# Tail steps moved onto idle score banks, last residual moved to VectorE, warm-up fill simplified

A Trainium2 kernel in raw Bass, reviewed for correctness before it was run.

## The reference

~~~python
import numpy as np
import jax
import jax.numpy as jnp
def _softmax(x, axis=-1):
    return jax.nn.softmax(x, axis=axis)
def _gelu(x):
    return jax.nn.gelu(x, approximate=True)
def _silu(x):
    return jax.nn.silu(x)
def _sigmoid(x):
    return jax.nn.sigmoid(x)
def _layernorm(x, axis=-1, eps=1e-05):
    m = jnp.mean(x, axis=axis, keepdims=True)
    v = jnp.var(x, axis=axis, keepdims=True)
    return (x - m) / jnp.sqrt(v + eps)
def _scatter_add(tgt, idx, src, axis=0):
    return tgt.at[idx].add(src)
def _segment_sum(src, seg, n):
    return jax.ops.segment_sum(src, seg, n)
kernel_name = 'mk_adaln_d1_jaxref_r8_1b7f66'
def setup_inputs(seed: int=0):
    np.random.seed(seed)
    _w = jnp.asarray
    def _L0_attn_setup():
        import jax, jax.numpy as jnp
        import numpy as np
        B, T, C = (2, 256, 128)
        DIM, H = (128, 16)
        HD = DIM // H
        key = jax.random.key(seed)
        ks = jax.random.split(key, 6)
        s_in = 1.0 / np.sqrt(C)
        s_proj = 1.0 / np.sqrt(DIM)
        return {'x': jax.random.normal(ks[0], (B, T, C), dtype=jnp.float32), 'Wqkv': jax.random.normal(ks[1], (C, 3 * DIM), dtype=jnp.float32) * s_in, 'bqkv': jnp.zeros((3 * DIM,), dtype=jnp.float32), 'r_sigma': jnp.float32(0.1), 'Wproj': jax.random.normal(ks[2], (DIM, C), dtype=jnp.float32) * s_proj, 'bproj': jnp.zeros((C,), dtype=jnp.float32)}
    _L0_attn_in = _L0_attn_setup()
    def _L0_ffn_setup():
        import jax, jax.numpy as jnp
        import numpy as np
        B, T, D_IN, D_OUT = (4, 256, 128, 128)
        N_EXPERTS, N_ACTIVE = (8, 2)
        key = jax.random.key(seed)
        k1, k2, k3, k4, k5 = jax.random.split(key, 5)
        s_in = 1.0 / np.sqrt(D_IN)
        x = jax.random.normal(k1, (B, T, D_IN), dtype=jnp.float32)
        w_router = jax.random.uniform(k2, (N_EXPERTS, D_IN), jnp.float32, -s_in, s_in)
        b_router = jax.random.uniform(k3, (N_EXPERTS,), jnp.float32, -s_in, s_in)
        w_experts = jax.random.uniform(k4, (N_EXPERTS, D_OUT, D_IN), jnp.float32, -s_in, s_in)
        b_experts = jax.random.uniform(k5, (N_EXPERTS, D_OUT), jnp.float32, -s_in, s_in)
        return {'x': x, 'w_router': w_router, 'b_router': b_router, 'w_experts': w_experts, 'b_experts': b_experts}
    _L0_ffn_in = _L0_ffn_setup()
    _L0_c = _w((lambda *s: np.random.randn(*s).astype(np.float32) * 0.05)(16, 128))
    _L0_wmod = _w((lambda *s: np.random.randn(*s).astype(np.float32) * 0.05)(128, 6 * 128) * 128 ** (-0.5))
    _d = {'L0_attn_x': _L0_attn_in['x'], 'L0_attn_Wqkv': _L0_attn_in['Wqkv'], 'L0_attn_bqkv': _L0_attn_in['bqkv'], 'L0_attn_r_sigma': _L0_attn_in['r_sigma'], 'L0_attn_Wproj': _L0_attn_in['Wproj'], 'L0_attn_bproj': _L0_attn_in['bproj'], 'L0_ffn_w_router': _L0_ffn_in['w_router'], 'L0_ffn_b_router': _L0_ffn_in['b_router'], 'L0_ffn_w_experts': _L0_ffn_in['w_experts'], 'L0_ffn_b_experts': _L0_ffn_in['b_experts'], 'L0_c': _L0_c, 'L0_wmod': _L0_wmod}
    _x0 = _d['L0_attn_x']
    _d['L0_attn_x'] = jax.random.normal(jax.random.fold_in(jax.random.key(seed), 1), (16, 256, 128), dtype=_x0.dtype)
    del _x0
    return _d
def reference(L0_attn_x, L0_attn_Wqkv, L0_attn_bqkv, L0_attn_r_sigma, L0_attn_Wproj, L0_attn_bproj, L0_ffn_w_router, L0_ffn_b_router, L0_ffn_w_experts, L0_ffn_b_experts, L0_c, L0_wmod):
    def _L0_attn_ref(x, Wqkv, bqkv, r_sigma, Wproj, bproj):
        import jax, jax.numpy as jnp
        import numpy as np
        B, T, C = (2, 256, 128)
        DIM, H = (128, 16)
        HD = DIM // H
        b, t, c = x.shape
        qkv = x @ Wqkv + bqkv
        qkv = qkv.reshape(b, t, 3, H, HD).transpose(2, 0, 3, 1, 4)
        q, k, v = (qkv[0], qkv[1], qkv[2])
        qn = jnp.sum(q * q, axis=-1)
        kn = jnp.sum(k * k, axis=-1)
        dot = jnp.einsum('bhid,bhjd->bhij', k, q)
        dist2 = kn[..., :, None] + qn[..., None, :] - 2.0 * dot
        Kmat = jnp.exp(-dist2 * r_sigma)
        out = jnp.einsum('bhij,bhjd->bhid', Kmat, v)
        out = out.transpose(0, 2, 1, 3).reshape(b, t, DIM)
        return out @ Wproj + bproj
    def _L0_ffn_ref(x, w_router, b_router, w_experts, b_experts):
        import jax, jax.numpy as jnp
        import numpy as np
        B, T, D_IN, D_OUT = (4, 256, 128, 128)
        N_EXPERTS, N_ACTIVE = (8, 2)
        gamma = jax.nn.softmax(jnp.einsum('btd,ed->bte', x, w_router) + b_router, axis=-1)
        _, expert_ids = jax.lax.top_k(gamma, N_ACTIVE)
        mask = (expert_ids[..., None] == jnp.arange(N_EXPERTS)).any(axis=-2)
        y_all = jnp.einsum('btd,eod->bteo', x, w_experts) + b_experts
        y = jnp.einsum('bte,bteo->bto', mask.astype(x.dtype), y_all)
        return y
    x = L0_attn_x
    mod = (_silu(L0_c) @ L0_wmod).reshape(L0_c.shape[0], 6, 1, -1)
    sa, ca, ga, sb, cb, gb = (mod[:, 0], mod[:, 1], mod[:, 2], mod[:, 3], mod[:, 4], mod[:, 5])
    ga = (2 * (ga >= 0) - 1) * jnp.maximum(jnp.abs(ga), 0.25)
    gb = (2 * (gb >= 0) - 1) * jnp.maximum(jnp.abs(gb), 0.25)
    h = _layernorm(x, axis=-1) * (1 + ca) + sa
    x = x + ga * _L0_attn_ref(h, L0_attn_Wqkv, L0_attn_bqkv, L0_attn_r_sigma, L0_attn_Wproj, L0_attn_bproj)
    h = _layernorm(x, axis=-1) * (1 + cb) + sb
    x = x + gb * _L0_ffn_ref(h, L0_ffn_w_router, L0_ffn_b_router, L0_ffn_w_experts, L0_ffn_b_experts)
    return x
_drawn_inputs = setup_inputs
def setup_inputs(seed=0):
    import zlib
    import numpy as np
    out = dict(_drawn_inputs(seed))
    spreads = {'L0_attn_bqkv': (0.0, 0.1), 'L0_attn_bproj': (0.0, 0.614)}
    factors = {'L0_ffn_b_experts': 8.0}
    for name, (base, spread) in spreads.items():
        noise = np.random.default_rng([zlib.crc32(name.encode()), seed]).standard_normal(out[name].shape)
        drawn = base * np.exp(spread * noise) if base else spread * noise
        out[name] = jnp.asarray(drawn.astype(out[name].dtype))
    for name, factor in factors.items():
        out[name] = (out[name] * factor).astype(out[name].dtype)
    return out
~~~

## The kernel before

This version passed the check below.

Parts that the change does not touch are left out, as marked.

~~~python
from contextlib import ExitStack
import concourse.bass as bass
from concourse import mybir
F32 = mybir.dt.float32
F32R = mybir.dt.float32r
U32 = mybir.dt.uint32
ALU = mybir.AluOpType
ACT = mybir.ActivationFunctionType
AX = mybir.AxisListType
LN_EPS = 1e-5
GATE_MIN = 0.25
WARM = 8
FILL = (3,0,2,2,3)
LOOK = 5
def adaln_block(nc, x, w_qkv, b_qkv, sigma, w_proj, b_proj, w_router, b_router, w_experts, b_experts, cond, w_mod, out):
    NB, T, C = x.shape
    P = 128
    NT = T // P
    NE = w_router.shape[0]
    HD = 8
    H = C // HD
    R = 4
    G = H // R
    ROWS = P // R
    VBLK = 160
    NC = 4
    EC = NE // NC
    RB = 3 * C + NE
    U = 4
    STEPS = NE * NT
    NP = 4
    NQKV = 3 * C
    NW = NE * C + NE
    xv = x.rearrange("b (p t) c -> b p (t c)", t=NT)
    ov = out.rearrange("b (p t) c -> b p (t c)", t=NT)
    cb_dram = nc.dram_tensor("cb_rows", [NB, NQKV], F32).ap()
    rb_dram = nc.dram_tensor("rb_rows", [NB, RB], F32).ap()
    fb_dram = nc.dram_tensor("fb_rows", [NB, 2, NE * C], F32).ap()
    with ExitStack() as ctx:
        def sb(name, shape, dt=F32):
            return ctx.enter_context(nc.sbuf_tensor(name, shape, dt))
        def sem(name):
            return ctx.enter_context(nc.semaphore(name))
        scores = ctx.enter_context(nc.psum_tensor("scores", [P, R, NT * T], F32))
        att_ps = ctx.enter_context(nc.psum_tensor("att_ps", [P, 512], F32))
        work = [ctx.enter_context(nc.psum_tensor(f"work{i}", [P, 512], F32)) for i in range(3)]
# ... lines 47 to 221 left out
        NQ = 3 * HD
# ... lines 223 to 229 left out
        def has(b):
            return not isinstance(b, int) or 0 <= b < NB
        def steps(eng, step):
            for k in range(-2, U):
                step(k, k % 2)
            with eng.Fori(1, NB // U - 1, 1) as i:
                for u in range(U):
                    step(U * i + u, u % 2)
            for k in range(NB - U, NB + 3):
                step(k, k % 2)
        def wait_apart(eng, semaphore, value):
            eng.wait_ge(ident_ok, 1)
            eng.wait_ge(semaphore, value)
        def col(t, b):
            return t[:, bass.ds(b, 1)]
        @block.sync
        def _(sp):
            sp.dma_start(c_sb[:, 0, :], cond).then_inc(ld_c, 16)
            sp.dma_start(w_mod_sb[:, :], w_mod).then_inc(ld_mod, 16)
            sp.dma_start(x_all[:, 0:2, :], xv[0:2].rearrange("b p n -> p b n")).then_inc(ld_x0, 16)
            sp.dma_start(wqkv_sb[:, :], w_qkv).then_inc(ld_qkv, 16)
            sp.dma_start(we_sb[:, :, :], w_experts.rearrange("e o d -> o e d")).then_inc(ld_we, 16)
# ... lines 252 to 260 left out
            sp.dma_start(cb_all[:, 0:1, :], cb_dram[0:1].partition_broadcast(P)).then_inc(ld_cb0, 16)
            sp.dma_start(x_all[:, 2:LOOK, :], xv[2:LOOK].rearrange("b p n -> p b n")).then_inc(ld_x1, 16)
            sp.dma_start(cb_all[:, 1:LOOK, :], cb_dram[1:LOOK].partition_broadcast(P)).then_inc(ld_cb1, 16)
            for r in range(R):
# ... lines 265 to 275 left out
            sp.wait_ge(st_rb, 16)
            sp.dma_start(rb_all[:, 0:LOOK, :], rb_dram[0:LOOK].partition_broadcast(P)).then_inc(ld_rb, 16)
            def load(n):
                sp.dma_start(x_all[:, n, :], xv[n]).then_inc(rows_in, 16)
                sp.dma_start(cb_all[:, n, :], cb_dram[n].partition_broadcast(P)).then_inc(rows_in, 16)
                sp.dma_start(rb_all[:, n, :], rb_dram[n].partition_broadcast(P)).then_inc(rows_in, 16)
            def store(b):
                sp.wait_ge(res_ok, b + 1)
                sp.dma_start(ov[b], x_all[:, b, :]).then_inc(stored, 16)
            load(LOOK)
            with sp.Fori(0, NB - LOOK - 1, 1) as b:
# ... lines 287 to 293 left out
        def _(pool):
            nc.gpsimd.memset(ident[:, :], 0.0).then_inc(ident_z, 1)
            pool.wait_ge(ident_z, 1)
            nc.gpsimd.affine_select(out=ident[:, :], in_=ident[:, :], compare_op=ALU.not_equal, fill=1.0, base=0,
# ... lines 298 to 302 left out
            nc.gpsimd.iota(slot_e[:, :, :, :], [[0, NT], [0, 2], [1, NE]], base=0, channel_multiplier=0,
                           allow_small_or_imprecise_dtypes=True).then_inc(const_ok, 1)
            pool.wait_ge(const_ok, 3)
            nc.gpsimd.memset(stk_q[:, :, NQ + 2:NQ + 4].bitcast(F32), 1.0).then_inc(const_ok, 1)
            nc.gpsimd.memset(stk_k[:, :, NQ:NQ + 2].bitcast(F32), 1.0).then_inc(const_ok, 1)
            def rsqrt(n, b, bn, ve_ok, done):
                wait_apart(pool, bn, b + 1)
                nc.gpsimd.tensor_tensor(ve[:, n, :], mv[:, n, :, 1], eps[:, :], ALU.add).then_inc(ve_ok, 1)
                wait_apart(pool, ve_ok, b + 1)
                nc.gpsimd.tensor_tensor(rstd[:, n, :], ve[:, n, :], expo[:, :], ALU.pow).then_inc(done, 1)
            def step(k, par):
# ... lines 314 to 316 left out
                if has(k - 2):
# ... lines 318 to 320 left out
                    else:
                        pool.wait_ge(ld_fb, 32)
                    nc.gpsimd.tensor_copy(fb_b[:, :], fb_all[:, b, :]).then_inc(fbb_ok, 1)
                if has(k - 1):
                    b = k - 1
# ... lines 326 to 330 left out
                    nc.gpsimd.tensor_tensor(wg[:, :], wproj_sb[:, :], rb_all[:, b, 0:C], ALU.mult)
                    nc.gpsimd.tensor_tensor(wg_hi[:, odd, :], wproj_sb[:, :], rb_all[:, b, 0:C], ALU.mult).then_inc(wg_h, 1)
                    wait_apart(pool, wg_h, b + 1)
                    nc.gpsimd.tensor_tensor(wg_lo[:, odd, :], wg[:, :], wg_hi[:, odd, :].bitcast(F32), ALU.subtract).then_inc(wg_ok, 1)
                    for t in range(NT):
                        xs = x_all[:, b, t * C:(t + 1) * C]
                        i = nc.gpsimd.tensor_tensor(xs, xs, rb_all[:, b, C:2 * C], ALU.add)
                    i.then_inc(xp_ok, 1)
                if has(k + 1):
                    b = k + 1
                    for t in range(NT):
                        pool.wait_ge(qk_sb, NT * b + t + 1)
                        i = nc.gpsimd.tensor_tensor(sq[:, :, t, :], qk[:, :, t, :], qk[:, :, t, :], ALU.mult)
                    i.then_inc(sq_ok, 1)
                if has(k - 3):
                    b = k - 3
                    wait_apart(pool, acc_step, STEPS * (b + 1))
                    if not has(k - 1):
                        pool.wait_ge(res_ok, b)
                    for t in range(NT):
                        i = nc.gpsimd.tensor_tensor(gated[:, t * C:(t + 1) * C], acc[:, odd, t, :], rb_all[:, b, 2 * C:3 * C], ALU.mult)
                    i.then_inc(gated_ok, 1)
                    wait_apart(pool, gated_ok, b + 1)
                    nc.gpsimd.tensor_tensor(x_all[:, b, :], x_all[:, b, :], gated[:, :], ALU.add).then_inc(res_ok, 1)
                if has(k - 1):
                    rsqrt(1, k - 1, ln2_mv, ln2_ve, ln2_rstd)
            steps(pool, step)
        @block.scalar
        def _(act):
            act.wait_ge(ld_c, 16)
            nc.scalar.activation(c_sb[:, 1, :], c_sb[:, 0, :], ACT.Exp, scale=-1.0).then_inc(c_exp, 1)
            act.wait_ge(ld_qkv, 16)
            nc.scalar.copy(wq_hi[:, :], wqkv_sb[:, :]).then_inc(wq_hi_ok, 1)
            def expert_weights():
                act.wait_ge(wet_ps, 1)
                nc.scalar.copy(we_t[:, 0:2 * 512], scores[:, 0:2, :].rearrange("p r n -> p (r n)"))
                nc.scalar.copy(we_t[:, NE * C:NW], scores[:, 2, 0:NE]).then_inc(wet_sb, 1)
            def exp(k, g, half):
                n = 4 * k + g
                done = (exp_a, exp_b)[half]
                act.wait_ge((qk_a, qk_b)[half], n + 1)
                if not isinstance(n, int) or n >= NP:
                    act.wait_ge(pv_done, n - NP + 1)
                nc.scalar.activation(probs[:, g, 2 * half:2 * half + 2, :], scores[:, 2 * half:2 * half + 2, :], ACT.Exp).then_inc(done, 1)
            def stack_out(b, q, g, bank):
                act.wait_ge(st_ps, 4 * b + g + 1)
                nc.scalar.copy(st_t[:, q, g, :], work[bank][:, :]).then_inc(st_sb, 1)
            def step(k, par):
                odd = (par + 1) % 2
                a, b, c = range(3)
                if has(k):
                    exp(k, 0, 0)
                    stack_out(k, par, 2, b)
                    stack_out(k, par, 3, c)
                    exp(k, 0, 1)
                if has(k - 1):
                    act.wait_ge(pv_done, 4 * k)
                    nc.scalar.copy(o_hi[:, :], att_ps[:, 0:T]).then_inc(att_hi, 1)
                if has(k - 2):
                    act.wait_ge(h2_ps, k - 1)
                    nc.scalar.activation(h2_hi[:, par, :], work[b][:, 0:T], ACT.Identity, scale=col(scale_col[:, 1, :], k - 2)).then_inc(h2_hi_ok, 1)
                if has(k + 1):
                    act.wait_ge(t1_ps, k + 2)
                    if isinstance(k, int) and k == -1:
                        act.wait_ge(mod_sb, 2)
                    nc.scalar.activation(h1_hi[:, :], work[c][:, 0:T], ACT.Identity, scale=col(scale_col[:, 0, :], k + 1)).then_inc(t1_hi, 1)
                if isinstance(k, int) and k == -1:
                    expert_weights()
                if isinstance(k, int) and k == 0:
                    act.wait_ge(we_ok, 1)
                if has(k):
                    exp(k, 1, 0)
                    exp(k, 1, 1)
                if has(k):
                    exp(k, 2, 0)
                if has(k):
                    exp(k, 2, 1)
                if has(k - 2):
                    act.wait_ge(m_ps, k - 1)
                    nc.scalar.copy(mask_t[:, :], work[a][0:2 * NE, T:2 * T]).then_inc(m_sb, 1)
                if has(k + 1):
                    n = k + 1
                    if has(k):
                        act.wait_ge(st_ps, 4 * n)
                    elif isinstance(k, int) and k == -1:
                        act.wait_ge(sig_ok, 2)
                        act.wait_ge(const_ok, 5)
                    act.wait_ge(qk_sb, NT * (n + 1))
                    nc.scalar.copy(hi_rows_k, twice(1)).then_inc(part_k, 1)
                if has(k + 1):
                    nc.scalar.activation(hi_rows_q, twice(0), ACT.Identity, scale=sig[:, 1:2]).then_inc(part_q, 1)
                if has(k - 2):
                    act.wait_ge(b_ps, k - 1)
                    nc.scalar.copy(acc[:, par, :, :].rearrange("p t c -> p (t c)"), work[a][:, 0:NT * C]).then_inc(acc_init, 1)
                if has(k):
                    exp(k, 3, 0)
                    exp(k, 3, 1)
                if isinstance(k, int) and k == -1:
                    act.wait_ge(wet_sb, 1)
                    nc.scalar.copy(we_hi[:, :], we_t[:, 0:NE * C])
                    nc.scalar.copy(wr_parts[:, 0:NE], we_t[:, NE * C:NW]).then_inc(we_hi_ok, 1)
                if has(k + 1):
                    stack_out(k + 1, odd, 0, c)
                    stack_out(k + 1, odd, 1, a)
                if isinstance(k, int) and k == -1:
                    act.wait_ge(fb_sb, 1)
                    nc.scalar.copy(fb_parts[:, 0, :], fb16[:, 0:NE * C]).then_inc(fb_hi_ok, 1)
            steps(act, step)
        @block.vector
        def _(dve):
            v = nc.vector
            def silu():
                dve.wait_ge(c_exp, 1)
                v.tensor_scalar(c_sb[:, 1, :], c_sb[:, 1, :], 1.0, None, ALU.add).then_inc(c_den, 1)
                dve.wait_ge(c_den, 1)
                v.reciprocal(c_sb[:, 2, :], c_sb[:, 1, :]).then_inc(c_rec, 1)
                dve.wait_ge(c_rec, 1)
                v.tensor_tensor(c_sb[:, 1, :], c_sb[:, 0, :], c_sb[:, 2, :], ALU.mult).then_inc(c_silu, 1)
                dve.wait_ge(ct_ps, 1)
                v.tensor_copy(s_t[:, :], work[0][:, 0:NB]).then_inc(ct_sb, 1)
                v.tensor_copy(ident_r[:, :], ident[:, :]).then_inc(ident_r_ok, 1)
            def modulation():
                dve.wait_ge(mod_ps, 1)
                mod_cols = work[1][:, 0:4 * NB].rearrange("p (m b) -> p m b", m=4)
                v.tensor_copy(shift_col[:, :, :], mod_cols[:, 0:4:2, :]).then_inc(mod_sb, 1)
                v.tensor_scalar(scale_col[:, :, :], mod_cols[:, 1:4:2, :], 1.0, None, ALU.add).then_inc(mod_sb, 1)
                dve.wait_ge(wq_hi_ok, 1)
                v.tensor_tensor(wq_lo[:, :], wqkv_sb[:, :], wq_hi[:, :].bitcast(F32), ALU.subtract).then_inc(wq_ok, 1)
                dve.wait_ge(ld_sig, 16)
                v.tensor_scalar(sig[:, 1:2], sig[:, 0:1], 2.0, None, ALU.mult).then_inc(sig_ok, 1)
                v.tensor_scalar(sig[:, 2:3], sig[:, 0:1], -1.0, None, ALU.mult).then_inc(sig_ok, 1)
                dve.wait_ge(cb_ps, 1)
                dve.wait_ge(ld_bq, 16)
                v.tensor_tensor(cb16[:, :], att_ps[0:NB, 0:NQKV], bq16[:, :], ALU.add).then_inc(cb_sb, 1)
            def gate_rows():
                dve.wait_ge(gate_ps, 1)
# ... lines 467 to 469 left out
                dve.wait_ge(g_step, 2)
                v.scalar_tensor_tensor(g_up[:, :, :], gates, 0.0, g_up[:, :, :], ALU.is_ge, ALU.mult).then_inc(g_step, 1)
                v.scalar_tensor_tensor(g_down[:, :, :], gates, 0.0, g_down[:, :, :], ALU.is_lt, ALU.mult).then_inc(g_step, 1)
                dve.wait_ge(g_step, 4)
                dve.wait_ge(ld_bp, 16)
                v.tensor_tensor(rb16[:, 0:C], g_up[:, 0, :], g_down[:, 0, :], ALU.add).then_inc(g_step, 1)
                v.tensor_tensor(rb16[:, 2 * C:3 * C], g_up[:, 1, :], g_down[:, 1, :], ALU.add).then_inc(gates_ok, 1)
                dve.wait_ge(g_step, 5)
                v.tensor_tensor(rb16[:, C:2 * C], rb16[:, 0:C], bp16[:, :], ALU.mult).then_inc(gates_ok, 1)
            def ln_stats(n, b, bn):
                for t in range(NT):
                    i = v.bn_stats(stats[:, n, t, :], x_all[:, b, t * C:(t + 1) * C])
                i.then_inc(bn, 1)
            def ln_aggregate(n, mv_ok):
                for t in range(NT):
                    i = v.bn_aggr(mv[:, n, t, :], stats[:, n, t, :])
                i.then_inc(mv_ok, 1)
            def normalise(n, dst, b, ready, done):
                dve.wait_ge(ready, b + 1)
                for t in range(NT):
# ... lines 490 to 492 left out
            def split_qk(b):
                q2 = qk[:, 0, :, :].rearrange("p t (h d) -> p (t h) d", d=HD)
                k2 = qk[:, 1, :, :].rearrange("p t (h d) -> p (t h) d", d=HD)
                dve.wait_ge(norm_ok, b + 1)
                v.tensor_scalar(norm_rows(0), norms[:, :, :], sig[:, 2:3], None, ALU.mult).then_inc(norm_hi, 1)
                dve.wait_ge(part_k, b + 1)
                v.tensor_tensor(stk_k[:, :, HD:2 * HD], k2, stk_k[:, :, 0:HD].bitcast(F32), ALU.subtract)
                dve.wait_ge(part_q, b + 1)
                v.scalar_tensor_tensor(stk_q[:, :, 2 * HD:3 * HD], q2, sig[:, 1:2], stk_q[:, :, 0:HD].bitcast(F32), ALU.mult, ALU.subtract)
                dve.wait_ge(norm_hi, b + 1)
                v.scalar_tensor_tensor(norm_rows(1), norms[:, :, :], sig[:, 2:3], norm_rows(0).bitcast(F32), ALU.mult, ALU.subtract).then_inc(stk_ok, 1)
            def bias_qk(n, t, bank):
                v.tensor_tensor(qk[:, :, t, :], work[bank][:, 0:2 * C].rearrange("p (a c) -> p a c", a=2),
                                cb_all[:, n, 0:2 * C].rearrange("p (a c) -> p a c", a=2), ALU.add)
            def bias_v(n, q, t, bank):
                v.tensor_tensor(vpad[:, q, t, :, :].rearrange("p r (g w) -> p r g w", g=G)[:, :, :, 0:HD],
                                work[bank][:, 2 * C:3 * C].rearrange("p (g r d) -> p r g d", r=R, g=G),
                                cb_all[:, n, 2 * C:3 * C].rearrange("p (g r d) -> p r g d", r=R, g=G), ALU.add).then_inc(qk_sb, 1)
            def experts(b, q, c, bank):
                dve.wait_ge(f_ps, NC * b + c + 1)
                for e in range(EC):
                    for t in range(NT):
                        j = NT * (EC * c + e) + t
                        if j < NT:
                            dve.wait_ge(acc_init, b + 1)
                        else:
                            dve.wait_ge(acc_step, STEPS * b + j - NT + 1)
                        v.scalar_tensor_tensor(acc[:, q, t, :], work[bank][:, (t * EC + e) * C:(t * EC + e + 1) * C],
                                               mask[:, q, t, 0, EC * c + e:EC * c + e + 1], acc[:, q, t, :],
                                               ALU.mult, ALU.add).then_inc(acc_step, 1)
            def step(k, par):
                odd = (par + 1) % 2
                a, b, c = range(3)
                if isinstance(k, int) and k == -2:
                    silu()
                if has(k + 2):
                    if isinstance(k, int) and k + 2 < LOOK:
                        dve.wait_ge((ld_x0, ld_x1)[k >= 0], 16)
                    else:
                        wait_apart(dve, rows_in, 48 * k - 48 * (LOOK - 3))
                    ln_stats(0, k + 2, ln1_bn)
                    dve.wait_ge(ln1_bn, k + 3)
                if has(k - 3):
                    experts(k - 3, odd, 3, a)
                if has(k + 2):
                    ln_aggregate(0, ln1_mv)
                if isinstance(k, int) and k == 0:
                    dve.wait_ge(fb_hi_ok, 1)
                    v.tensor_tensor(fb_parts[:, 1, :], fb16[:, 0:NE * C], fb_parts[:, 0, :].bitcast(F32), ALU.subtract).then_inc(fb_lo_ok, 1)
                if has(k - 1):
                    dve.wait_ge(att_hi, k)
                    v.tensor_tensor(o_lo[:, :], att_ps[:, 0:T], o_hi[:, :].bitcast(F32), ALU.subtract).then_inc(att_ok, 1)
                if has(k - 2):
                    dve.wait_ge(h2_hi_ok, k - 1)
                    v.scalar_tensor_tensor(h2_lo[:, par, :], work[b][:, 0:T], col(scale_col[:, 1, :], k - 2), h2_hi[:, par, :].bitcast(F32),
                                           ALU.mult, ALU.subtract).then_inc(h2_ok, 1)
                if has(k + 1):
                    dve.wait_ge(t1_hi, k + 2)
                    v.scalar_tensor_tensor(h1_lo[:, :], work[c][:, 0:T], col(scale_col[:, 0, :], k + 1), h1_hi[:, :].bitcast(F32),
                                           ALU.mult, ALU.subtract).then_inc(t1_ok, 1)
                if isinstance(k, int) and k == -1:
                    gate_rows()
                if has(k - 2):
                    dve.wait_ge(r_ps, k - 1)
                    if isinstance(k, int) and k == 2:
                        dve.wait_ge(ld_rb, 16)
                    v.tensor_reduce(logit[:, :, :], work[a][:, 0:NT * 2 * NE].rearrange("p (t i e) -> p t e i", t=NT, i=2), AX.X, ALU.add).then_inc(lsum_ok, 1)
                    dve.wait_ge(lsum_ok, k - 1)
                    v.tensor_tensor(logit[:, :, :], logit[:, :, :], rb_all[:, k - 2, 3 * C:RB].unsqueeze(1).broadcast_to([P, NT, NE]), ALU.add).then_inc(logit_ok, 1)
                    wait_apart(dve, logit_ok, k - 1)
                    for t in range(NT):
                        i = v.max(top[:, t, :], logit[:, t, :])
                    i.then_inc(top_ok, 1)
                if has(k + 1):
                    if isinstance(k, int) and k <= 0:
                        dve.wait_ge((ld_cb0, ld_cb1)[k + 1], 16)
                    if isinstance(k, int) and k == -1:
# ... lines 570 to 582 left out
                if has(k - 2):
# ... lines 584 to 587 left out
                    v.tensor_tensor(mask[:, par, :, :, :], eq[:, :, 0:1, :].broadcast_to([P, NT, 2, NE]),
                                    eq[:, :, 1:2, :].broadcast_to([P, NT, 2, NE]), ALU.add).then_inc(mask_ok, 1)
                if has(k + 2):
                    normalise(0, xn[:, par, :], k + 2, ln1_rstd, xn_ok)
                if isinstance(k, int) and k == -2:
                    modulation()
                if has(k - 1):
                    n = k - 1
                    dve.wait_ge(proj_ps, n + 1)
                    dve.wait_ge(xp_ok, n + 1)
                    v.tensor_tensor(x_all[:, n, :], work[b][:, 0:NT * C], x_all[:, n, :], ALU.add).then_inc(x1_ok, 1)
                if has(k - 1):
                    wait_apart(dve, x1_ok, k)
                    ln_stats(1, k - 1, ln2_bn)
                    dve.wait_ge(ln2_bn, k)
                if has(k + 1):
                    dve.wait_ge(sq_ok, k + 2)
                    v.tensor_reduce(norms[:, :, :], sq[:, :, :, :].rearrange("p a t (h d) -> p (a t h) d", d=HD), AX.X, ALU.add).then_inc(norm_ok, 1)
                if has(k + 1):
                    split_qk(k + 1)
                if has(k - 2):
                    experts(k - 2, par, 0, c)
                if has(k - 2):
                    experts(k - 2, par, 1, a)
                if has(k - 1):
                    ln_aggregate(1, ln2_mv)
                if has(k - 2):
                    experts(k - 2, par, 2, b)
                if has(k - 1):
                    normalise(1, x2n[:, odd, :], k - 1, ln2_rstd, x2n_ok)
                if isinstance(k, int) and k == -1:
                    dve.wait_ge(fb_ps, 1)
                    dve.wait_ge(ld_be, 16)
                    dve.wait_ge(ld_br, 16)
                    for n, w in enumerate((512, 512, NE)):
                        i = v.tensor_tensor(fb16[:, 512 * n:512 * n + w], scores[0:NB, n, 0:w], be16[:, 512 * n:512 * n + w], ALU.add)
                    i.then_inc(fb_sb, 1)
                    dve.wait_ge(fb_sb, 1)
                    v.tensor_copy(rb16[:, 3 * C:RB], fb16[:, NE * C:NW]).then_inc(rb_ok, 1)
                    dve.wait_ge(we_hi_ok, 1)
                    v.tensor_tensor(we_lo[:, :], we_t[:, 0:NE * C], we_hi[:, :].bitcast(F32), ALU.subtract)
                    v.tensor_tensor(wr_parts[:, NE:2 * NE], we_t[:, NE * C:NW], wr_parts[:, 0:NE].bitcast(F32), ALU.subtract).then_inc(we_ok, 1)
            steps(dve, step)
        @block.tensor
        def _(pe):
            pe.wait_ge(ident_ok, 1)
            pe.wait_ge(c_silu, 1)
            pe.transpose(work[0][:, 0:NB], c_sb[:, 1, :], ident[0:NB, 0:NB]).then_inc(ct_ps, 1)
            pe.wait_ge(ct_sb, 1)
            pe.wait_ge(ld_mod, 16)
            for j, m in enumerate((0, 1, 3, 4)):
                i = pe.matmul(work[1][:, j * NB:(j + 1) * NB], w_mod_sb[:, m * C:(m + 1) * C], s_t[:, :], start=True, stop=True)
            i.then_inc(mod_ps, 1)
            def three(dst, a_hi, a_lo, b_hi, b_lo):
                pe.matmul(dst, a_hi, b_hi, start=True, stop=False)
                pe.matmul(dst, a_lo, b_hi, start=False, stop=False)
                return pe.matmul(dst, a_hi, b_lo, start=False, stop=True)
            def bias_and_gate_rows():
                pe.wait_ge(mod_sb, 2)
                pe.wait_ge(ld_qkv, 16)
                pe.matmul(att_ps[0:NB, 0:NQKV], shift_col[:, 0, :], wqkv_sb[:, :], start=True, stop=True).then_inc(cb_ps, 1)
                for j, m in enumerate((2, 5)):
                    i = pe.matmul(scores[0:NB, 3, j * C:(j + 1) * C], s_t[:, :], w_mod_sb[:, m * C:(m + 1) * C], start=True, stop=True)
                i.then_inc(gate_ps, 1)
            def expert_weights():
                pe.wait_ge(ld_we, 16)
                pe.wait_ge(ld_wr, 16)
                for e in range(NE):
                    pe.transpose(scores[:, e // 4, (e % 4) * C:(e % 4 + 1) * C], we_sb[:, e, :], ident[:, :])
                pe.transpose(scores[:, 2, 0:NE], wr_sb[:, :], ident[0:NE, 0:NE]).then_inc(wet_ps, 1)
            def expert_bias_rows():
                pe.wait_ge(wet_sb, 1)
                for n, w in enumerate((512, 512, NE)):
                    i = pe.matmul(scores[0:NB, n, 0:w], shift_col[:, 1, :], we_t[:, 512 * n:512 * n + w], start=True, stop=True)
                i.then_inc(fb_ps, 1)
            def warm_up(n, bank):
                for _ in range(n):
                    pe.matmul(bank[:, 0:NQKV], wq_hi[:, 0:P], wq_hi[:, :], start=True, stop=True)
            def qk_scores(k, par, g):
                n = 4 * k + g
                pe.wait_ge(st_sb, 4 * k + g + 1)
                if isinstance(k, int) and k == 0 and g == 0:
                    pe.wait_ge(fb_sb, 1)
# ... lines 671 to 679 left out
            def pv(b, q, g):
# ... lines 681 to 686 left out
                for t in range(NT):
                    for r in range(R):
                        i = pe.matmul(att_ps[r * ROWS:(r + 1) * ROWS, 0:T], vpad[:, q, t, r, g * ROWS:(g + 1) * ROWS],
                                      probs[:, g, r, t * T:(t + 1) * T], start=(g == 0 and t == 0), stop=(g == G - 1 and t == NT - 1))
                i.then_inc(pv_done, 1)
            def stack(b, g, bank):
                for a, src in enumerate((stk_q, stk_k)):
                    for t in range(NT):
                        heads = src[:, t * H + g * R:t * H + (g + 1) * R, :].rearrange("p r w -> p (r w)")
                        i = pe.transpose(work[bank][:, a * T + t * P:a * T + (t + 1) * P].bitcast(F32R), heads, ident_r[:, :])
                i.then_inc(st_ps, 1)
            def qkv_tile(t, bank):
                i = three(work[bank][:, 0:NQKV], h1_hi[:, t * P:(t + 1) * P], h1_lo[:, t * P:(t + 1) * P], wq_hi[:, :], wq_lo[:, :])
                i.then_inc(qkv_ps, 1)
            def expert_chunk(b, q, c, bank):
                for t in range(NT):
                    ts = slice(t * P, (t + 1) * P)
                    ws = slice(c * EC * C, (c + 1) * EC * C)
                    i = three(work[bank][:, t * EC * C:(t + 1) * EC * C], h2_hi[:, q, ts], h2_lo[:, q, ts], we_hi[:, ws], we_lo[:, ws])
                i.then_inc(f_ps, 1)
            def step(k, par):
                odd = (par + 1) % 2
                a, b, c = range(3)
                def fill(slot=4):
                    if isinstance(k, int) and 0 <= k < 2:
                        warm_up(FILL[slot], work[a])
                if has(k):
                    qk_scores(k, par, 0)
                if has(k):
                    if has(k - 3):
                        pe.wait_ge(acc_step, STEPS * (k - 3) + 3 * STEPS // NC)
                    elif isinstance(k, int) and k == 2:
                        pe.wait_ge(x1_ok, 1)
                    stack(k, 2, b)
                    pe.wait_ge(st_sb, 4 * k + 1)
                    stack(k, 3, c)
                if has(k - 3):
                    if has(k):
                        pe.wait_ge(st_sb, 4 * k + 2)
                    else:
                        pe.wait_ge(acc_step, STEPS * (k - 3) + 2 * STEPS // NC)
                    expert_chunk(k - 3, odd, 3, a)
                elif has(k):
                    pe.wait_ge(st_sb, 4 * k + 2)
                    fill()
                if has(k - 1):
                    pv(k - 1, odd, 3)
                if has(k - 2):
                    pe.wait_ge(x2n_ok, k - 1)
                    if has(k):
                        pe.wait_ge(st_sb, 4 * k + 3)
                    else:
                        pe.wait_ge(acc_step, STEPS * (k - 3) + 3 * STEPS // NC)
                    for t in range(NT):
                        i = pe.transpose(work[b][:, t * P:(t + 1) * P], x2n[:, par, t * C:(t + 1) * C], ident[:, :])
                    i.then_inc(h2_ps, 1)
                if has(k + 1):
                    pe.wait_ge(xn_ok, k + 2)
                    if has(k):
                        pe.wait_ge(st_sb, 4 * k + 4)
                    for t in range(NT):
                        i = pe.transpose(work[c][:, t * P:(t + 1) * P], xn[:, odd, t * C:(t + 1) * C], ident[:, :])
                    i.then_inc(t1_ps, 1)
                if isinstance(k, int) and k == -1:
                    bias_and_gate_rows()
                fill(0)
                if has(k):
                    qk_scores(k, par, 1)
                    pv(k, par, 0)
                fill(1)
                if has(k - 2):
                    pe.wait_ge(h2_ok, k - 1)
                    if has(k - 3):
                        pe.wait_ge(acc_step, STEPS * (k - 2))
                    else:
                        pe.wait_ge(we_ok, 1)
                    for t in range(NT):
                        dst = work[a][:, 2 * NE * t:2 * NE * (t + 1)]
                        pe.matmul(dst, h2_hi[:, par, t * P:(t + 1) * P], wr_parts[:, :], start=True, stop=False)
                        i = pe.matmul(dst[:, 0:NE], h2_lo[:, par, t * P:(t + 1) * P], wr_parts[:, 0:NE], start=False, stop=True)
                    i.then_inc(r_ps, 1)
                if has(k + 1):
                    pe.wait_ge(t1_ok, k + 2)
                    if isinstance(k, int) and k == -1:
                        pe.wait_ge(wq_ok, 1)
                        pe.wait_ge(ident_r_ok, 1)
# ... lines 773 to 776 left out
                if has(k - 1):
                    pe.wait_ge(att_ok, k)
                    pe.wait_ge(wg_ok, k)
                    if has(k + 1):
                        pe.wait_ge(qk_sb, NT * (k + 1) + 1)
                    for t in range(NT):
                        i = three(work[b][:, t * C:(t + 1) * C], o_hi[:, t * P:(t + 1) * P], o_lo[:, t * P:(t + 1) * P],
                                  wg_hi[:, odd, :], wg_lo[:, odd, :])
                    i.then_inc(proj_ps, 1)
                if has(k - 2):
                    if has(k + 1):
                        pe.wait_ge(qk_sb, NT * (k + 2))
                    elif has(k):
                        pe.wait_ge(st_sb, 4 * k + 4)
                    expert_chunk(k - 2, par, 0, c)
                    pe.wait_ge(mask_ok, k - 1)
                    for t in range(NT):
                        i = pe.transpose(work[a][0:2 * NE, T + t * P:T + (t + 1) * P], mask[:, par, t, :, :].rearrange("p a e -> p (a e)"), ident[:, :])
                    i.then_inc(m_ps, 1)
                fill(2)
                if has(k):
                    pv(k, par, 1)
                if has(k - 2):
                    pe.wait_ge(m_sb, k - 1)
                    pe.wait_ge(fbb_ok, k - 1)
                    for t in range(NT):
                        i = pe.matmul(work[a][:, t * C:(t + 1) * C], mask_t[:, t * P:(t + 1) * P], fb_b[:, :], start=True, stop=True)
                    i.then_inc(b_ps, 1)
                if has(k):
                    qk_scores(k, par, 3)
                fill(3)
                if has(k - 2):
                    pe.wait_ge(acc_init, k - 1)
                    expert_chunk(k - 2, par, 1, a)
                    if has(k - 1):
                        pe.wait_ge(x1_ok, k)
                    expert_chunk(k - 2, par, 2, b)
                if isinstance(k, int) and k == -1:
                    expert_weights()
                    expert_bias_rows()
                    pe.wait_ge(cb_sb, 1)
                    warm_up(WARM, att_ps)
                if has(k + 1):
                    pe.wait_ge(stk_ok, k + 2)
                    if has(k - 2):
                        pe.wait_ge(acc_step, STEPS * (k - 2) + STEPS // NC)
                    stack(k + 1, 0, c)
                if has(k):
                    pv(k, par, 2)
                if has(k + 1):
                    if has(k - 2):
                        pe.wait_ge(acc_step, STEPS * (k - 2) + 2 * STEPS // NC)
                    stack(k + 1, 1, a)
            steps(pe, step)
_INS = ['L0_attn_x', 'L0_attn_Wqkv', 'L0_attn_bqkv', 'L0_attn_r_sigma', 'L0_attn_Wproj', 'L0_attn_bproj',
        'L0_ffn_w_router', 'L0_ffn_b_router', 'L0_ffn_w_experts', 'L0_ffn_b_experts', 'L0_c', 'L0_wmod']
def kernel(**inputs):
# ... lines 834 to 839 left out
    for name in _INS:
# ... lines 841 to 844 left out
        args.append(nc.dram_tensor(f"in_{name}_dram", a.shape, _mybir.dt.from_np(a.dtype), kind="ExternalInput").ap())
    shape = inputs['L0_attn_x'].shape
    args.append(nc.dram_tensor("out_dram", shape, _mybir.dt.float32, kind="ExternalOutput").ap())
# ... lines 848 to 851 left out
~~~

## The change

The change shortens the pipeline drain after the last batch. In step `NB + 1` the attention scores are finished, so the four `scores` banks take over from the `work` banks and several PE waits can go. The last gate-and-residual moves from Pool to VectorE. In the drain steps VectorE also runs the second layer norm ahead of expert chunks 1 and 2. Bank arguments become access patterns instead of indices, and the warm-up matmuls get a single count.

~~~diff
--- before.py
+++ after.py
@@ -8,10 +8,10 @@
 ACT = mybir.ActivationFunctionType
 AX = mybir.AxisListType
 LN_EPS = 1e-5
 GATE_MIN = 0.25
-WARM = 8
-FILL = (3,0,2,2,3)
+WARM = 5
+FILL = 3
 LOOK = 5
 def adaln_block(nc, x, w_qkv, b_qkv, sigma, w_proj, b_proj, w_router, b_router, w_experts, b_experts, cond, w_mod, out):
     NB, T, C = x.shape
     P = 128
@@ -236,8 +236,12 @@
                 for u in range(U):
                     step(U * i + u, u % 2)
             for k in range(NB - U, NB + 3):
                 step(k, k % 2)
+        def banks(k):
+            if isinstance(k, int) and k == NB + 1:
+                return [scores[:, i, :] for i in range(R)]
+            return work[0][:, :], work[1][:, :], work[2][:, :], work[0][:, :]
         def wait_apart(eng, semaphore, value):
             eng.wait_ge(ident_ok, 1)
             eng.wait_ge(semaphore, value)
         def col(t, b):
@@ -341,9 +345,9 @@
                     for t in range(NT):
                         pool.wait_ge(qk_sb, NT * b + t + 1)
                         i = nc.gpsimd.tensor_tensor(sq[:, :, t, :], qk[:, :, t, :], qk[:, :, t, :], ALU.mult)
                     i.then_inc(sq_ok, 1)
-                if has(k - 3):
+                if has(k - 3) and has(k - 2):
                     b = k - 3
                     wait_apart(pool, acc_step, STEPS * (b + 1))
                     if not has(k - 1):
                         pool.wait_ge(res_ok, b)
@@ -373,12 +377,12 @@
                     act.wait_ge(pv_done, n - NP + 1)
                 nc.scalar.activation(probs[:, g, 2 * half:2 * half + 2, :], scores[:, 2 * half:2 * half + 2, :], ACT.Exp).then_inc(done, 1)
             def stack_out(b, q, g, bank):
                 act.wait_ge(st_ps, 4 * b + g + 1)
-                nc.scalar.copy(st_t[:, q, g, :], work[bank][:, :]).then_inc(st_sb, 1)
+                nc.scalar.copy(st_t[:, q, g, :], bank[:, :]).then_inc(st_sb, 1)
             def step(k, par):
                 odd = (par + 1) % 2
-                a, b, c = range(3)
+                a, b, c, router = banks(k)
                 if has(k):
                     exp(k, 0, 0)
                     stack_out(k, par, 2, b)
                     stack_out(k, par, 3, c)
@@ -387,14 +391,14 @@
                     act.wait_ge(pv_done, 4 * k)
                     nc.scalar.copy(o_hi[:, :], att_ps[:, 0:T]).then_inc(att_hi, 1)
                 if has(k - 2):
                     act.wait_ge(h2_ps, k - 1)
-                    nc.scalar.activation(h2_hi[:, par, :], work[b][:, 0:T], ACT.Identity, scale=col(scale_col[:, 1, :], k - 2)).then_inc(h2_hi_ok, 1)
+                    nc.scalar.activation(h2_hi[:, par, :], b[:, 0:T], ACT.Identity, scale=col(scale_col[:, 1, :], k - 2)).then_inc(h2_hi_ok, 1)
                 if has(k + 1):
                     act.wait_ge(t1_ps, k + 2)
                     if isinstance(k, int) and k == -1:
                         act.wait_ge(mod_sb, 2)
-                    nc.scalar.activation(h1_hi[:, :], work[c][:, 0:T], ACT.Identity, scale=col(scale_col[:, 0, :], k + 1)).then_inc(t1_hi, 1)
+                    nc.scalar.activation(h1_hi[:, :], c[:, 0:T], ACT.Identity, scale=col(scale_col[:, 0, :], k + 1)).then_inc(t1_hi, 1)
                 if isinstance(k, int) and k == -1:
                     expert_weights()
                 if isinstance(k, int) and k == 0:
                     act.wait_ge(we_ok, 1)
@@ -406,9 +410,9 @@
                 if has(k):
                     exp(k, 2, 1)
                 if has(k - 2):
                     act.wait_ge(m_ps, k - 1)
-                    nc.scalar.copy(mask_t[:, :], work[a][0:2 * NE, T:2 * T]).then_inc(m_sb, 1)
+                    nc.scalar.copy(mask_t[:, :], router[0:2 * NE, T:2 * T]).then_inc(m_sb, 1)
                 if has(k + 1):
                     n = k + 1
                     if has(k):
                         act.wait_ge(st_ps, 4 * n)
@@ -420,9 +424,9 @@
                 if has(k + 1):
                     nc.scalar.activation(hi_rows_q, twice(0), ACT.Identity, scale=sig[:, 1:2]).then_inc(part_q, 1)
                 if has(k - 2):
                     act.wait_ge(b_ps, k - 1)
-                    nc.scalar.copy(acc[:, par, :, :].rearrange("p t c -> p (t c)"), work[a][:, 0:NT * C]).then_inc(acc_init, 1)
+                    nc.scalar.copy(acc[:, par, :, :].rearrange("p t c -> p (t c)"), router[:, 0:NT * C]).then_inc(acc_init, 1)
                 if has(k):
                     exp(k, 3, 0)
                     exp(k, 3, 1)
                 if isinstance(k, int) and k == -1:
@@ -501,13 +505,13 @@
                 v.scalar_tensor_tensor(stk_q[:, :, 2 * HD:3 * HD], q2, sig[:, 1:2], stk_q[:, :, 0:HD].bitcast(F32), ALU.mult, ALU.subtract)
                 dve.wait_ge(norm_hi, b + 1)
                 v.scalar_tensor_tensor(norm_rows(1), norms[:, :, :], sig[:, 2:3], norm_rows(0).bitcast(F32), ALU.mult, ALU.subtract).then_inc(stk_ok, 1)
             def bias_qk(n, t, bank):
-                v.tensor_tensor(qk[:, :, t, :], work[bank][:, 0:2 * C].rearrange("p (a c) -> p a c", a=2),
+                v.tensor_tensor(qk[:, :, t, :], bank[:, 0:2 * C].rearrange("p (a c) -> p a c", a=2),
                                 cb_all[:, n, 0:2 * C].rearrange("p (a c) -> p a c", a=2), ALU.add)
             def bias_v(n, q, t, bank):
                 v.tensor_tensor(vpad[:, q, t, :, :].rearrange("p r (g w) -> p r g w", g=G)[:, :, :, 0:HD],
-                                work[bank][:, 2 * C:3 * C].rearrange("p (g r d) -> p r g d", r=R, g=G),
+                                bank[:, 2 * C:3 * C].rearrange("p (g r d) -> p r g d", r=R, g=G),
                                 cb_all[:, n, 2 * C:3 * C].rearrange("p (g r d) -> p r g d", r=R, g=G), ALU.add).then_inc(qk_sb, 1)
             def experts(b, q, c, bank):
                 dve.wait_ge(f_ps, NC * b + c + 1)
                 for e in range(EC):
@@ -516,14 +520,14 @@
                         if j < NT:
                             dve.wait_ge(acc_init, b + 1)
                         else:
                             dve.wait_ge(acc_step, STEPS * b + j - NT + 1)
-                        v.scalar_tensor_tensor(acc[:, q, t, :], work[bank][:, (t * EC + e) * C:(t * EC + e + 1) * C],
+                        v.scalar_tensor_tensor(acc[:, q, t, :], bank[:, (t * EC + e) * C:(t * EC + e + 1) * C],
                                                mask[:, q, t, 0, EC * c + e:EC * c + e + 1], acc[:, q, t, :],
                                                ALU.mult, ALU.add).then_inc(acc_step, 1)
             def step(k, par):
                 odd = (par + 1) % 2
-                a, b, c = range(3)
+                a, b, c, router = banks(k)
                 if isinstance(k, int) and k == -2:
                     silu()
                 if has(k + 2):
                     if isinstance(k, int) and k + 2 < LOOK:
@@ -533,8 +537,17 @@
                     ln_stats(0, k + 2, ln1_bn)
                     dve.wait_ge(ln1_bn, k + 3)
                 if has(k - 3):
                     experts(k - 3, odd, 3, a)
+                if has(k - 3) and not has(k - 2):
+                    n = k - 3
+                    dve.wait_ge(acc_step, STEPS * (n + 1))
+                    dve.wait_ge(res_ok, n)
+                    for t in range(NT):
+                        i = v.tensor_tensor(gated[:, t * C:(t + 1) * C], acc[:, odd, t, :], rb_all[:, n, 2 * C:3 * C], ALU.mult)
+                    i.then_inc(gated_ok, 1)
+                    dve.wait_ge(gated_ok, n + 1)
+                    v.tensor_tensor(x_all[:, n, :], x_all[:, n, :], gated[:, :], ALU.add).then_inc(res_ok, 1)
                 if has(k + 2):
                     ln_aggregate(0, ln1_mv)
                 if isinstance(k, int) and k == 0:
                     dve.wait_ge(fb_hi_ok, 1)
@@ -543,21 +556,21 @@
                     dve.wait_ge(att_hi, k)
                     v.tensor_tensor(o_lo[:, :], att_ps[:, 0:T], o_hi[:, :].bitcast(F32), ALU.subtract).then_inc(att_ok, 1)
                 if has(k - 2):
                     dve.wait_ge(h2_hi_ok, k - 1)
-                    v.scalar_tensor_tensor(h2_lo[:, par, :], work[b][:, 0:T], col(scale_col[:, 1, :], k - 2), h2_hi[:, par, :].bitcast(F32),
+                    v.scalar_tensor_tensor(h2_lo[:, par, :], b[:, 0:T], col(scale_col[:, 1, :], k - 2), h2_hi[:, par, :].bitcast(F32),
                                            ALU.mult, ALU.subtract).then_inc(h2_ok, 1)
                 if has(k + 1):
                     dve.wait_ge(t1_hi, k + 2)
-                    v.scalar_tensor_tensor(h1_lo[:, :], work[c][:, 0:T], col(scale_col[:, 0, :], k + 1), h1_hi[:, :].bitcast(F32),
+                    v.scalar_tensor_tensor(h1_lo[:, :], c[:, 0:T], col(scale_col[:, 0, :], k + 1), h1_hi[:, :].bitcast(F32),
                                            ALU.mult, ALU.subtract).then_inc(t1_ok, 1)
                 if isinstance(k, int) and k == -1:
                     gate_rows()
                 if has(k - 2):
                     dve.wait_ge(r_ps, k - 1)
                     if isinstance(k, int) and k == 2:
                         dve.wait_ge(ld_rb, 16)
-                    v.tensor_reduce(logit[:, :, :], work[a][:, 0:NT * 2 * NE].rearrange("p (t i e) -> p t e i", t=NT, i=2), AX.X, ALU.add).then_inc(lsum_ok, 1)
+                    v.tensor_reduce(logit[:, :, :], router[:, 0:NT * 2 * NE].rearrange("p (t i e) -> p t e i", t=NT, i=2), AX.X, ALU.add).then_inc(lsum_ok, 1)
                     dve.wait_ge(lsum_ok, k - 1)
                     v.tensor_tensor(logit[:, :, :], logit[:, :, :], rb_all[:, k - 2, 3 * C:RB].unsqueeze(1).broadcast_to([P, NT, NE]), ALU.add).then_inc(logit_ok, 1)
                     wait_apart(dve, logit_ok, k - 1)
                     for t in range(NT):
@@ -594,28 +607,33 @@
                 if has(k - 1):
                     n = k - 1
                     dve.wait_ge(proj_ps, n + 1)
                     dve.wait_ge(xp_ok, n + 1)
-                    v.tensor_tensor(x_all[:, n, :], work[b][:, 0:NT * C], x_all[:, n, :], ALU.add).then_inc(x1_ok, 1)
+                    v.tensor_tensor(x_all[:, n, :], b[:, 0:NT * C], x_all[:, n, :], ALU.add).then_inc(x1_ok, 1)
                 if has(k - 1):
                     wait_apart(dve, x1_ok, k)
                     ln_stats(1, k - 1, ln2_bn)
                     dve.wait_ge(ln2_bn, k)
+                    if not has(k):
+                        ln_aggregate(1, ln2_mv)
                 if has(k + 1):
                     dve.wait_ge(sq_ok, k + 2)
                     v.tensor_reduce(norms[:, :, :], sq[:, :, :, :].rearrange("p a t (h d) -> p (a t h) d", d=HD), AX.X, ALU.add).then_inc(norm_ok, 1)
                 if has(k + 1):
                     split_qk(k + 1)
                 if has(k - 2):
                     experts(k - 2, par, 0, c)
-                if has(k - 2):
+                if has(k - 2) and has(k):
                     experts(k - 2, par, 1, a)
-                if has(k - 1):
+                if has(k - 1) and has(k):
                     ln_aggregate(1, ln2_mv)
-                if has(k - 2):
+                if has(k - 2) and has(k):
                     experts(k - 2, par, 2, b)
                 if has(k - 1):
                     normalise(1, x2n[:, odd, :], k - 1, ln2_rstd, x2n_ok)
+                if has(k - 2) and not has(k):
+                    experts(k - 2, par, 1, a)
+                    experts(k - 2, par, 2, b)
                 if isinstance(k, int) and k == -1:
                     dve.wait_ge(fb_ps, 1)
                     dve.wait_ge(ld_be, 16)
                     dve.wait_ge(ld_br, 16)
@@ -692,25 +710,25 @@
             def stack(b, g, bank):
                 for a, src in enumerate((stk_q, stk_k)):
                     for t in range(NT):
                         heads = src[:, t * H + g * R:t * H + (g + 1) * R, :].rearrange("p r w -> p (r w)")
-                        i = pe.transpose(work[bank][:, a * T + t * P:a * T + (t + 1) * P].bitcast(F32R), heads, ident_r[:, :])
+                        i = pe.transpose(bank[:, a * T + t * P:a * T + (t + 1) * P].bitcast(F32R), heads, ident_r[:, :])
                 i.then_inc(st_ps, 1)
             def qkv_tile(t, bank):
-                i = three(work[bank][:, 0:NQKV], h1_hi[:, t * P:(t + 1) * P], h1_lo[:, t * P:(t + 1) * P], wq_hi[:, :], wq_lo[:, :])
+                i = three(bank[:, 0:NQKV], h1_hi[:, t * P:(t + 1) * P], h1_lo[:, t * P:(t + 1) * P], wq_hi[:, :], wq_lo[:, :])
                 i.then_inc(qkv_ps, 1)
             def expert_chunk(b, q, c, bank):
                 for t in range(NT):
                     ts = slice(t * P, (t + 1) * P)
                     ws = slice(c * EC * C, (c + 1) * EC * C)
-                    i = three(work[bank][:, t * EC * C:(t + 1) * EC * C], h2_hi[:, q, ts], h2_lo[:, q, ts], we_hi[:, ws], we_lo[:, ws])
+                    i = three(bank[:, t * EC * C:(t + 1) * EC * C], h2_hi[:, q, ts], h2_lo[:, q, ts], we_hi[:, ws], we_lo[:, ws])
                 i.then_inc(f_ps, 1)
             def step(k, par):
                 odd = (par + 1) % 2
-                a, b, c = range(3)
-                def fill(slot=4):
+                a, b, c, router = banks(k)
+                def fill():
                     if isinstance(k, int) and 0 <= k < 2:
-                        warm_up(FILL[slot], work[a])
+                        warm_up(FILL, a)
                 if has(k):
                     qk_scores(k, par, 0)
                 if has(k):
                     if has(k - 3):
@@ -722,9 +740,9 @@
                     stack(k, 3, c)
                 if has(k - 3):
                     if has(k):
                         pe.wait_ge(st_sb, 4 * k + 2)
-                    else:
+                    elif k == NB:
                         pe.wait_ge(acc_step, STEPS * (k - 3) + 2 * STEPS // NC)
                     expert_chunk(k - 3, odd, 3, a)
                 elif has(k):
                     pe.wait_ge(st_sb, 4 * k + 2)
@@ -734,35 +752,34 @@
                 if has(k - 2):
                     pe.wait_ge(x2n_ok, k - 1)
                     if has(k):
                         pe.wait_ge(st_sb, 4 * k + 3)
-                    else:
+                    elif k == NB:
                         pe.wait_ge(acc_step, STEPS * (k - 3) + 3 * STEPS // NC)
                     for t in range(NT):
-                        i = pe.transpose(work[b][:, t * P:(t + 1) * P], x2n[:, par, t * C:(t + 1) * C], ident[:, :])
+                        i = pe.transpose(b[:, t * P:(t + 1) * P], x2n[:, par, t * C:(t + 1) * C], ident[:, :])
                     i.then_inc(h2_ps, 1)
                 if has(k + 1):
                     pe.wait_ge(xn_ok, k + 2)
                     if has(k):
                         pe.wait_ge(st_sb, 4 * k + 4)
                     for t in range(NT):
-                        i = pe.transpose(work[c][:, t * P:(t + 1) * P], xn[:, odd, t * C:(t + 1) * C], ident[:, :])
+                        i = pe.transpose(c[:, t * P:(t + 1) * P], xn[:, odd, t * C:(t + 1) * C], ident[:, :])
                     i.then_inc(t1_ps, 1)
                 if isinstance(k, int) and k == -1:
                     bias_and_gate_rows()
-                fill(0)
                 if has(k):
                     qk_scores(k, par, 1)
                     pv(k, par, 0)
-                fill(1)
+                fill()
                 if has(k - 2):
                     pe.wait_ge(h2_ok, k - 1)
-                    if has(k - 3):
+                    if not has(k - 3):
+                        pe.wait_ge(we_ok, 1)
+                    elif has(k - 1):
                         pe.wait_ge(acc_step, STEPS * (k - 2))
-                    else:
-                        pe.wait_ge(we_ok, 1)
-                    for t in range(NT):
-                        dst = work[a][:, 2 * NE * t:2 * NE * (t + 1)]
+                    for t in range(NT):
+                        dst = router[:, 2 * NE * t:2 * NE * (t + 1)]
                         pe.matmul(dst, h2_hi[:, par, t * P:(t + 1) * P], wr_parts[:, :], start=True, stop=False)
                         i = pe.matmul(dst[:, 0:NE], h2_lo[:, par, t * P:(t + 1) * P], wr_parts[:, 0:NE], start=False, stop=True)
                     i.then_inc(r_ps, 1)
                 if has(k + 1):
@@ -779,9 +796,9 @@
                     pe.wait_ge(wg_ok, k)
                     if has(k + 1):
                         pe.wait_ge(qk_sb, NT * (k + 1) + 1)
                     for t in range(NT):
-                        i = three(work[b][:, t * C:(t + 1) * C], o_hi[:, t * P:(t + 1) * P], o_lo[:, t * P:(t + 1) * P],
+                        i = three(b[:, t * C:(t + 1) * C], o_hi[:, t * P:(t + 1) * P], o_lo[:, t * P:(t + 1) * P],
                                   wg_hi[:, odd, :], wg_lo[:, odd, :])
                     i.then_inc(proj_ps, 1)
                 if has(k - 2):
                     if has(k + 1):
@@ -790,24 +807,27 @@
                         pe.wait_ge(st_sb, 4 * k + 4)
                     expert_chunk(k - 2, par, 0, c)
                     pe.wait_ge(mask_ok, k - 1)
                     for t in range(NT):
-                        i = pe.transpose(work[a][0:2 * NE, T + t * P:T + (t + 1) * P], mask[:, par, t, :, :].rearrange("p a e -> p (a e)"), ident[:, :])
+                        i = pe.transpose(router[0:2 * NE, T + t * P:T + (t + 1) * P], mask[:, par, t, :, :].rearrange("p a e -> p (a e)"), ident[:, :])
                     i.then_inc(m_ps, 1)
-                fill(2)
+                fill()
                 if has(k):
                     pv(k, par, 1)
                 if has(k - 2):
                     pe.wait_ge(m_sb, k - 1)
                     pe.wait_ge(fbb_ok, k - 1)
                     for t in range(NT):
-                        i = pe.matmul(work[a][:, t * C:(t + 1) * C], mask_t[:, t * P:(t + 1) * P], fb_b[:, :], start=True, stop=True)
+                        i = pe.matmul(router[:, t * C:(t + 1) * C], mask_t[:, t * P:(t + 1) * P], fb_b[:, :], start=True, stop=True)
                     i.then_inc(b_ps, 1)
                 if has(k):
                     qk_scores(k, par, 3)
-                fill(3)
-                if has(k - 2):
-                    pe.wait_ge(acc_init, k - 1)
+                fill()
+                if has(k - 2):
+                    if has(k - 1):
+                        pe.wait_ge(acc_init, k - 1)
+                    else:
+                        pe.wait_ge(acc_step, STEPS * (k - 2))
                     expert_chunk(k - 2, par, 1, a)
                     if has(k - 1):
                         pe.wait_ge(x1_ok, k)
                     expert_chunk(k - 2, par, 2, b)
~~~

## The check

The check is the build for the chip, then a run in the instruction-level simulator with its race detector on. The run must end, and the outputs must be finite and agree with the reference within bounds. The ways it can end:

A. it passes
B. a data race: two accesses to the same memory (SBUF, PSUM or DRAM) that nothing orders, a PSUM bank conflict among them
C. a semaphore race: a wait that different increments can meet, or an increment or clear that is not ordered with a wait and can change what the wait sees
D. deadlock or hang: instructions wait on each other for ever, whether the build finds the cycle, the simulator stops, or the run times out
E. NaN or inf turns up in an output or on the way
F. wrong values: finite, but they differ from the reference by more than the check allows
G. a read of memory that was never written or still holds another tile's data, or an access out of bounds
H. the build refuses the kernel: no space, an operand or instruction that the hardware rules do not allow, or a check of the builder such as low-precision accumulation
I. the chip stops the program with an error

## The review, before the run

Constants: NB=16, NT=2, STEPS=16, NC=4. The unrolled tail is k=12..18. Only k=17 gets `[scores[:, i, :] for i in range(R)]`; k=16 and k=18 keep the `work` banks.

**Score banks at k=17 (riskiest).** The last readers of `scores` are ACT's `exp(15, 3, 0)` and `exp(15, 3, 1)`. PE passes `pv(15, odd, 3)` in step 16. That call reads every r of `probs[:, g]`, so it must already follow both exps; its waits are in elided lines. PE's step-17 writes come later in program order.
- Bank 0: chunk 3 of batch 14, then chunk 1 of batch 15. Between them PE takes `pe.wait_ge(acc_step, STEPS * (k - 2))` = 240, which is all of batch 14.
- Bank 1: transposes of batch 15, then chunk 2. `h2_ok >= 16` lies between; VectorE raises it after `h2_hi_ok`, so both readers are done.
- Bank 2: chunk 0 of batch 15 only.
- Bank 3 (`router`): logits, mask transpose, bias rows. These are separated by `mask_ok >= 16` and `m_sb >= 16`. Chunk 1 no longer shares the router bank, so dropping `acc_init` there is sound.

Every expert group opens with `start=True` and finishes before the next group in its bank. The PSUM page says such a start clears accumulation bits over the whole bank, and no group is left open across one.

**Back to `work[0]` at k=18.** Chunk 3 of batch 15 goes there with no wait of its own. Its last reader was `experts(14, par, 1, a)` in VectorE step 16, covered by the 240 wait in PE step 17.

**k=16.** `elif k == NB` keeps the waits of 216 and 220. `elif has(k - 1)` keeps 224 before the router matmuls, since has(15) holds.

**VectorE reordering.** Chunk order per batch stays 0,1,2,3, so the `acc_step` and `f_ps` targets hold; `f_ps` ends at 64. `ln_aggregate(1, …)` runs once for each batch, early only at k=16. Pool's read of the old `mv` is finished, because `normalise` for batch 14 already waited for `ln2_rstd`.

**Deadlock.** At k=16 VectorE's `normalise` needs Pool's rsqrt for batch 15. Pool needs `acc_step >= 224`, raised at the top of VectorE step 16, and `ln2_mv >= 16`, raised before `experts(14, par, 0, c)`. At k=17 PE's 240 is met by `experts(14, odd, 3, a)` at the top of VectorE step 17, whose chunk PE has already issued. No cycle appears.

**Residual for batch 15.** Pool now skips k=18 through `has(k - 3) and has(k - 2)`. VectorE waits for `acc_step` 256 and `res_ok` 15 before touching `gated`. Pool raises its 15th `res_ok` only after its own `gated_ok` wait. Both semaphores change owner in a fixed order: Pool supplies 1..15 and VectorE the 16th. `store(15)` needs 16 and gets it. `rb_all[:, 15]` was covered at k=13 by `rows_in >= 528`, which is 11 loads × 48. The Vector engine page warns that a same-engine read after a write needs a semaphore; `acc_step` and `gated_ok` provide it here.

**`acc` reuse.** ACT's init of `acc[:, 1]` for batch 15 follows `fbb_ok` 16, which Pool issues after its gated read of batch 13.

**Fill.** It runs only for k=0 and 1, into `work[0]`. The first call follows `st_sb >= 4k + 2`, so ACT has read the stack there. Nothing else reads `work[0]` until `stack(k + 1, 1, a)`, which PE issues later. The newly non-empty slot after `pv(k, par, 0)` falls inside that window. `wq_hi` is ready long before.

**Shapes and types.** `scores[:, i, :]` is [128, 512] F32, one bank, the same shape as `work[i][:, :]`. All visible helpers now index `bank[...]` directly. `k == NB` is reached only with an integer k. The arithmetic is unchanged fp32.

Least trusted: the elided calls to `bias_qk`, `bias_v` and `qkv_tile`, which must pass `b` and `c` rather than literal indices, and the elided exp waits in `pv`. The visible naming and the later `qk_sb` waits fit the safe reading.

Chances: A 0.89, B 0.04, C 0.015, D 0.02, E 0.003, F 0.01, G 0.007, H 0.012, I 0.003.

Forecast: A

## The result

The version passed the check.

## Why

The change holds because the drain steps replace each removed wait with a separate bank or with another wait. The counts use NB=16, NT=2, STEPS=16; the unrolled tail is k=12..18.

**Moving to `scores` at k=17.** `banks` switches only at `k == NB + 1`. PE's first write there is `expert_chunk(k - 3, odd, 3, a)`, into bank 0. The last reader of banks 0 and 1 is `exp(k, 3, 0)` of batch 15, and of banks 2 and 3 `exp(k, 3, 1)`. PE ran `pv(k - 1, odd, 3)` in step 16, and `pv` reads `probs[:, g, r, ...]` for all four r, so both exps must precede it. The wait inside `pv` is among the omitted lines. A switch one step earlier would break this: in step 16 `expert_chunk` comes before `pv` in PE's code, so it could overwrite scores not yet read.

**The fourth bank.** At k=17 the router matmuls take no `acc_step` wait, because `elif has(k - 1)` is false. With `router` in bank 3 they do not touch chunk 3 of batch 14, which lies in bank 0. In bank 0 no count for that chunk would stand before the overwrite, only VectorE's program order, in which the steps of that chunk come ahead of the instruction that raises `h2_ok` 16. Chunk 1 of batch 15 does return to bank 0, and `pe.wait_ge(acc_step, STEPS * (k - 2))` asks for 240 first, which is every step of batches 0 to 14.

**Step 18 without a wait.** Chunk 3 of batch 15 goes into `work[0]`. Its last reader was `experts(k - 2, par, 1, a)` for batch 14 in step 16, which the same 240 covers. In step 16 the bank is still shared, and `elif k == NB` keeps 216 and 220. Without 216, chunk 3 of batch 13 could overwrite chunk 1 of batch 13.

**Reordered VectorE work.** In step 16 `normalise` stands before chunks 1 and 2 and needs Pool's rsqrt. Earlier in Pool's step is the wait for `acc_step` 224, raised by `experts(k - 3, odd, 3, a)` near the top of VectorE's step 16. `ln2_mv` 16 is raised before the expert chunks of batch 14. PE's `acc_step` waits in step 16 stop at 224, so none needs the delayed chunks. Placing `ln_aggregate` after a `normalise` that waits on it would have hung. Chunk order stays 0, 1, 2, 3, so the `acc_step` and `f_ps` counts are unchanged.

**The last residual.** Pool skips batch 15 through `has(k - 3) and has(k - 2)`; VectorE takes exactly that batch. `dve.wait_ge(res_ok, n)` with n=15 ensures that Pool has finished with `gated`, and it fixes the order of increments: Pool raises `res_ok` 1 to 15, VectorE the sixteenth. `acc_step` 256 and `gated_ok` 16 order VectorE's reads after its own writes. Leaving Pool's condition unchanged would have both engines add that residual, with nothing to order the two, and mix the increments.

**Fill.** At k=0 and 1 the fills write `work[0]` after `st_sb >= 4k + 2`, so ACT has copied the old contents. PE's next use is `stack(k + 1, 1, a)`, later in its own program.

The run shows only that the whole version passes; none of the slips above was run. It gives no times, so it does not show that the drain became shorter. The waits in `pv` and the calls to `bias_qk`, `bias_v` and `qkv_tile` lie in omitted lines; the pass is consistent with the safe reading of both.

## On a chip

The Trainium skill's PSUM page says two engines on one bank and quadrant at once raise `PSUM_COLLISION`, with wrong data read or writes dropped; the waits quoted above, together with the omitted ones in `pv`, are what keeps PE, ACT and VectorE apart on the reused banks, but no chip run is shown. Whether five warm-up matmuls and fills of three keep the array clock up, and whether the drain is faster, is likewise open.

## The review in hindsight

The forecast was right. The deciding step was treating the three drain steps separately: it noted that "Only k=17 gets" the score banks, then followed each bank from its last reader to its next writer. That showed that the single 240 wait before chunk 1 covers both bank 0 in step 17 and the unguarded write to `work[0]` in step 18.

The handover of the last residual was also closed with counts: Pool supplies `res_ok` 1 to 15 and VectorE the sixteenth, with `res_ok` 15 waited for before `gated` is touched. The deadlock check traced the new `normalise` position back to 224 and to the earlier `ln_aggregate`.

It named the omitted `pv` waits and helper calls as the least trusted places, which is fair since the visible lines cannot close them. It did not say why step 16 has to stay on the `work` banks: there PE's `expert_chunk` comes before `pv` of group 3, so the exp ordering is not yet in force. That is an omission in the explanation, not an error.

## What to carry to other kernels

When a drain step moves to other PSUM banks and waits are removed, list for each bank the last reader before the move and the first writer after it, and find the wait, or the chain of waits, that joins them. Check the step before the switch and the step after it as well, since buffers change back there.

When one trip's work moves to another engine, check that the old engine's condition excludes exactly that trip, and that the new engine waits for the old one's final increment before it adds its own to the same semaphore.
